# A change to a kernel

A Trainium2 kernel in raw Bass. Each change is traced through the code before it is run; then its result is given, and at the end why.

## The inputs

From the reference program:

~~~python
kernel_name = 'mk_gnn_ffn_d2_gnn_r8_13be2c'
~~~

The reference program's inputs, by name, type and shape:

~~~text
x: float32 [2500, 1024]
src: int32 [40000]
dst: int32 [40000]
edge_weight: float32 [40000]
L0_gnn_W: float32 [1024, 1024]
L0_ffn_ln1_g: float32 [1024]
L0_ffn_ln1_b: float32 [1024]
L0_ffn_w1: float32 [512, 1024]
L0_ffn_b1: float32 [512]
L0_ffn_ln2_g: float32 [512]
L0_ffn_ln2_b: float32 [512]
L0_ffn_w2: float32 [1024, 512]
L0_ffn_b2: float32 [1024]
L1_gnn_W: float32 [4, 1024, 256]
L1_gnn_a_l: float32 [4, 256]
L1_gnn_a_r: float32 [4, 256]
L1_ffn_router_w: float32 [1024, 8]
L1_ffn_router_b: float32 [8]
L1_ffn_sw1: float32 [1024, 256]
L1_ffn_sb1: float32 [256]
L1_ffn_sw2: float32 [256, 1024]
L1_ffn_sb2: float32 [1024]
L1_ffn_rw1: float32 [8, 1024, 256]
L1_ffn_rb1: float32 [8, 256]
L1_ffn_rw2: float32 [8, 256, 1024]
L1_ffn_rb2: float32 [8, 1024]
~~~

## The kernel

This version passes the check below. Parts that the changes do not touch are left out, as marked.

~~~python
from contextlib import ExitStack
import concourse.bass as bass
from concourse import mybir
F32 = mybir.dt.float32
F32R = mybir.dt.float32r
BF16 = mybir.dt.bfloat16
I32 = mybir.dt.int32
U32 = mybir.dt.uint32
ALU = mybir.AluOpType
ACT = mybir.ActivationFunctionType
AX = mybir.AxisListType
P = 128
N_NODES = 2500
N_EDGES = 40000
D = 1024
KD = D // P
HALF = 512
EPS = 1e-5
# ... lines 19 to 21 left out
EP, EC = 125, 320
GT = 2
NG = (N_EDGES + NT * (GT * P - 1)) // (GT * P)
NE = NG * GT
# ... lines 26 to 28 left out
HEADS = 4
HF = D // HEADS
SLOPE = 0.2
BIG = 1e30
FAR = 1e6
NATIVE = 3
AHEAD = 4
EXPERTS = 8
EH = 256
TOPK = 2
NPAIR = NT * TOPK
PG = (N_NODES * TOPK + EXPERTS * (GT * P - 1)) // (GT * P)
PG += PG % 2
PT = PG * GT
# ... lines 43 to 50 left out
PRODUCTS = 6 * KD
EL_LEAD = 40
Z_FIRST = 80
# ... lines 54 to 59 left out
RING = 6
# ... lines 61 to 69 left out
    def done(self, ins):
        ins.then_inc(self.sem, 1)
        self.n = self.n + 1
    def link(self, ins):
        self.done(ins)
        self.eng.wait_ge(self.sem, self.n)
def at_least(eng, sem, value):
    if not isinstance(value, int) or value > 0:
        eng.wait_ge(sem, value)
class Item:
    def __init__(self, j, unroll, off):
        self.j, self.unroll, self.off = j, unroll, off
        self.i = j * unroll + off
    def buf(self, count):
        return self.off % count
    def turn(self, count):
        return self.j * (self.unroll // count) + self.off // count
# ... lines 87 to 90 left out
        def item(lag):
            if (first and b < lag) or (last and b >= lag):
                return None
            return Item(j, unroll, b - lag)
# ... lines 95 to 118 left out
    def sb(self, name, shape, dt=F32):
        return self.ctx.enter_context(self.nc.sbuf_tensor(name, shape, dt))
# ... lines 121 to 134 left out
        sb, sem = a.sb, a.sem
# ... lines 136 to 573 left out
def gather_groups(nc, pool, r, g, table):
    for i in range(NG):
        at_least(pool, r.multiplied, i - 3)
        for q in range(GT):
            slot = i % 4 * GT + q
            pool.indirect_dma_start(
                out=r.rows[:, slot, :], out_offset=None, in_=table,
                in_offset=bass.IndirectOffsetOnAxis(ap=g.src[:, i * GT + q:i * GT + q + 1], axis=0),
            ).then_inc(r.gathered[slot], 16)
def stage_first_graph(nc, g):
    with ExitStack() as ctx:
        a = Alloc(nc, ctx)
        r = Named(
            rows=a.sb("g0_rows", [P, 4 * GT, D]),
            gathered=[a.sem(f"g0_gathered{k}") for k in range(4 * GT)],
            **{s: a.sem(f"g0_{s}") for s in ("multiplied", "pace")})
        share = a.sb("g0_share", [P, 4, P])
        goes = a.sb("g0_goes", [P, 4, P], F32R)
        scaled_hi, scaled_lo = a.sb("g0_scaled_hi", [P, 2, D], F32R), a.sb("g0_scaled_lo", [P, 2, D], F32R)
        sums = a.psum("g0_sums", [P, 4, 2, HALF])
        share_ready, added, scaled_ready, split_ready = (
            a.sem(f"g0_{n}") for n in ("share_ready", "added", "scaled_ready", "split_ready"))
# ... lines 596 to 601 left out
        def _(act):
            s = nc.scalar
            def body(item, b):
                it = item(2)
                if it:
                    k, m = it.buf(4), it.buf(2)
                    act.wait_ge(r.gathered[k * GT + 1], (it.turn(4) + 1) * 16)
                    at_least(act, r.multiplied, it.i - 1)
                    act.sem_inc(r.pace, 1)
                    s.activation(scaled_hi[:, m, :], r.rows[:, k * GT + 1, :], ACT.Copy,
                                 scale=g.weight[:, bass.ds(it.i * GT + 1, 1)]).then_inc(scaled_ready, 1)
            in_steps(act, NG, 4, body, lead=2)
        @block.tensor
        def _(pe):
            def body(item, b):
                it = item(3)
                if it:
# ... lines 619 to 621 left out
                    pe.wait_ge(r.gathered[k * GT], (it.turn(4) + 1) * 16)
# ... lines 623 to 630 left out
                    mm.then_inc(r.multiplied, 1)
            in_steps(pe, NG, 4, body, lead=2)
        @block.vector
        def _(dve):
            v = nc.vector
            def body(item, b):
                it = item(2)
                if it:
# ... lines 639 to 641 left out
                    dve.sem_inc(r.pace, 1)
# ... lines 643 to 647 left out
                if it:
                    tile = dve.value_load(g.ntile[0:1, bass.ds(it.i, 1)], min_val=0, max_val=NT - 1)
                    to = x_flat[:, bass.ds(tile * D, D)]
                    dve.wait_ge(r.multiplied, it.i + 1)
                    at_least(dve, added, it.i)
                    v.tensor_tensor(to, to, sums[:, it.buf(4)].rearrange("p h n -> p (h n)"), ALU.add).then_inc(added, 1)
                it = item(0)
                if it:
                    k = it.buf(4)
                    at_least(dve, r.multiplied, it.i - 3)
                    dve.sem_inc(r.pace, 1)
                    v.tensor_scalar(share[:, k, :], g.iota1[:], g.place[:, bass.ds(it.i * GT, 1)],
                                    g.weight[:, bass.ds(it.i * GT, 1)], ALU.is_equal, ALU.mult)
                    v.tensor_scalar(goes[:, k, :], g.iota1[:], g.place[:, bass.ds(it.i * GT + 1, 1)], None,
                                    ALU.is_equal).then_inc(share_ready, 1)
            in_steps(dve, NG, 4, body, lead=2)
def stage_first_ffn(nc, g):
    with ExitStack() as ctx:
        a = Alloc(nc, ctx)
        sb = lambda n, s, dt=F32: a.sb(f"f0_{n}", s, dt)
# ... lines 668 to 678 left out
        rows = sb("rows", [P, 2, D])
# ... lines 680 to 712 left out
        def _(pool):
# ... lines 714 to 716 left out
            for s in range(STEPS):
                n = tile_of(s, 1)
                if n is not None:
                    pool.wait_ge(rows_ready, n + 1)
                    q.tensor_tensor(rows[:, n % 2, :], rows[:, n % 2, :], gain1[:], ALU.mult).then_inc(rows_scaled, 1)
# ... lines 722 to 730 left out
        def _(pe):
# ... lines 732 to 734 left out
            for c in range(KD):
                for k in range(2):
                    mm = t.matmul(h1[:, 0, :], shift1_parts[:, k, c:c + 1].to_broadcast([P, P]), t1[:, c, :],
                                  start=c == 0 and k == 0, stop=c == KD - 1 and k == 1)
            mm.then_inc(bias_summed, 1)
            def second_shift():
                pe.wait_ge(t2_ready, 1)
                for h in range(2):
                    for c in range(KH):
                        for k in range(2):
                            mm = t.matmul(h2[:, 0, h, :], shift2_parts[:, k, c:c + 1].to_broadcast([P, P]),
                                          t2[:, c, h * HALF:(h + 1) * HALF], start=c == 0 and k == 0,
                                          stop=c == KH - 1 and k == 1)
                mm.then_inc(bias_summed, 1)
            for s in range(STEPS):
# ... lines 750 to 760 left out
                if n is not None:
# ... lines 762 to 767 left out
                    for c in range(KD):
                        for m, part in enumerate((hi, lo)):
                            mm = t.matmul(h1[:, k, :], part[:, k, c, :], t1[:, c, :], start=c == 0 and m == 0,
                                          stop=c == KD - 1 and m == 1)
                    mm.then_inc(h1_ready, 1)
# ... lines 773 to 782 left out
                if n is not None:
# ... lines 784 to 787 left out
                    for h in range(2):
                        for c in range(KH):
                            for m, part in enumerate((hi2, lo2)):
                                mm = t.matmul(h2[:, k, h, :], part[:, k, c, :], t2[:, c, h * HALF:(h + 1) * HALF],
                                              start=c == 0 and m == 0, stop=c == KH - 1 and m == 1)
                    mm.then_inc(h2_ready, 1)
        @block.scalar
        def _(act):
            s_ = nc.scalar
            s_.copy(t1[:].rearrange("p c n -> p (c n)"), g.t1[:].rearrange("p c n -> p (c n)")).then_inc(t1_ready, 1)
            def high(s):
                n = tile_of(s, 2)
                if n is not None:
                    act.wait_ge(turned_ready, n + 1)
                    at_least(act, h1_ready, n - 1)
                    s_.copy(hi[:, n % 2].rearrange("p k n -> p (k n)"),
                            turned[:].rearrange("p h n -> p (h n)")).then_inc(hi_ready, 1)
            for s in range(STEPS):
                if s <= 3:
                    high(s)
                for k, (first, end, at) in enumerate(FIRST_NORM):
                    if at == s:
                        act.wait_ge(mv_ready, end)
                        s_.activation(std[:, first:end], mv[:, first:end, 1], ACT.Sqrt, bias=eps_eps[:, 0:1],
                                      scale=1.0 + EPS).then_inc(std_ready, 1)
                for k, (first, end, at) in enumerate(SECOND_NORM):
                    if at == s:
                        act.wait_ge(mv2_ready, end)
                        s_.activation(std2[:, first:end], mv2[:, first:end, 1], ACT.Sqrt,
                                      bias=g.eps[:, 0:1]).then_inc(std2_ready, 1)
                n = tile_of(s, 0)
                if n is not None:
                    act.wait_ge(rstd_ready, 1 + max(k for k in range(len(FIRST_NORM)) if FIRST_NORM[k][0] <= n))
                    at_least(act, turned_ready, n - 1)
                    s_.activation(rows[:, n % 2, :], g.x_all[:, n, :], ACT.Identity, bias=nmr[:, n:n + 1],
                                  scale=rstd[:, n:n + 1]).then_inc(rows_ready, 1)
# ... lines 824 to 830 left out
                if n is not None:
# ... lines 832 to 835 left out
                    s_.activation(rows2[:, n % 2, :], hidden[:, n, :], ACT.Identity, bias=nmr2[:, n:n + 1],
                                  scale=rstd2[:, n:n + 1]).then_inc(rows2_ready, 1)
# ... lines 838 to 845 left out
        def _(dve):
# ... lines 847 to 853 left out
            def scales(first, end, mv, std, rstd, nmr, ready):
                st.link(v.reciprocal(rstd[:, first:end], std[:, first:end]))
                v.scalar_tensor_tensor(out=nmr[:, first:end], in0=mv[:, first:end, 0], scalar=-1.0,
                                       in1=rstd[:, first:end], op0=ALU.mult, op1=ALU.mult).then_inc(ready, 1)
# ... lines 858 to 930 left out
def attention_turns():
    left = NT * PRODUCTS - Z_FIRST
    spread = NE - BATCHES[-1]
    done = Z_FIRST
    yield None, range(0, Z_FIRST)
    for n in range(NE):
        upto = Z_FIRST + min(left, left * (n + 1) // spread)
        yield n, range(done, upto)
        done = upto
def stage_attention(nc, g):
    with ExitStack() as ctx:
        a = Alloc(nc, ctx)
        sb = lambda n, s, dt=F32: a.sb(f"t_{n}", s, dt)
# ... lines 944 to 956 left out
        apart = sb("apart", [P, 8, P], F32R)
# ... lines 958 to 964 left out
        PAIRS, SC = NT // GT, 4 * HEADS
# ... lines 966 to 985 left out
        def _(sp):
# ... lines 987 to 993 left out
            for t in range(NT):
                sp.wait_ge(z_kept, 2 * t + 2)
                sp.dma_start(g.z1[t * P:(t + 1) * P, :], zout[:, t % 2, :]).then_inc(stored[t % 2], 16)
# ... lines 997 to 1000 left out
        def _(pool):
            q = nc.gpsimd
            pool.wait_ge(el_stored, 16)
            for n in range(NE):
                at_least(pool, taken, n - EL_LEAD)
                q.indirect_dma_start(
                    out=g.edge_el[:, n, :], out_offset=None, in_=g.el,
                    in_offset=bass.IndirectOffsetOnAxis(ap=g.src[:, n:n + 1], axis=0),
                ).then_inc(el_in[BATCH_OF[n]], 16)
        @block.tensor
        def _(pe):
# ... lines 1012 to 1021 left out
            def score_pair(i):
# ... lines 1023 to 1026 left out
                for c in range(KD):
                    for m, part in enumerate((pair_hi, pair_lo)):
                        mm = t.matmul(masked[0:SC, k, 0:GT * P], g.att[:, c, :], part[:, k, c, :],
                                      start=c == 0 and m == 0, stop=c == KD - 1 and m == 1)
                mm.then_inc(scores_ready, 1)
# ... lines 1032 to 1050 left out
            def z_product(j):
                n, h, c, part = j // PRODUCTS, j // (PRODUCTS // 2) % 2, j // 3 % KD, j % 3
# ... lines 1053 to 1062 left out
                mm = t.matmul(z[:, h, :], left[:, k, c, :], right[:, c, h * HALF:(h + 1) * HALF],
                              start=c == 0 and part == 0, stop=c == KD - 1 and part == 2)
                if (j + 1) % (PRODUCTS // 2) == 0:
                    mm.then_inc(z_ready, 1)
                if j % PRODUCTS == PRODUCTS // 2 and n + 1 < NT:
                    turn_tile(n + 1, NT + n + 1)
            def turn_rows(b):
                pe.wait_ge(parts_ready, b + 1)
# ... lines 1071 to 1075 left out
            def mask_chunk(n):
# ... lines 1077 to 1079 left out
                pe.wait_ge(apart_ready, n + 1)
# ... lines 1081 to 1096 left out
        def _(act):
            s = nc.scalar
            def high(n, count):
                act.wait_ge(turned_ready, count + 1)
                if count < NT:
                    at_least(act, scores_ready, n // GT - 1)
                    s.copy(pair_hi[:, n // GT % 2, :, n % GT * P:(n % GT + 1) * P],
                           bank_of(count)[:].rearrange("p h (c n) -> p (h c) n", n=P)).then_inc(hi_ready, 1)
                else:
                    at_least(act, z_ready, 2 * (n - 1))
                    s.copy(hi[:, n % 2].rearrange("p k n -> p (k n)"),
                           bank_of(count)[:].rearrange("p h n -> p (h n)")).then_inc(hi_ready, 1)
            def normed(n):
                s.activation(g.x_all[:, n, :], g.x_all[:, n, :], ACT.Identity, bias=nmr[:, n:n + 1],
                             scale=rstd[:, n:n + 1]).then_inc(xn_odd, 1)
            s.activation(std[:], g.node_mv[:, :, 1], ACT.Sqrt, bias=g.eps[:, 0:1]).then_inc(std_ready, 1)
# ... lines 1113 to 1120 left out
            for k in range(KD // 2):
                if k == 1:
                    high(0, NT)
# ... lines 1124 to 1130 left out
            def set_apart(n):
                at_least(act, masked_ready, n - 7)
                s.activation(apart[:, n % 8, :], g.iota1[:], ACT.Square,
                             bias=minus_place[:, n:n + 1]).then_inc(apart_ready, 1)
            def rows(b):
# ... lines 1136 to 1140 left out
            for n, products in attention_turns():
# ... lines 1142 to 1144 left out
                else:
                    if n in COPY_BEFORE:
                        rows(COPY_BEFORE[n])
                    if n + ahead < NE:
                        set_apart(n + ahead)
                for j in products:
                    if j % PRODUCTS == PRODUCTS // 2 and j // PRODUCTS + 1 < NT:
                        high(j // PRODUCTS + 1, NT + j // PRODUCTS + 1)
# ... lines 1153 to 1155 left out
        def _(dve):
# ... lines 1157 to 1182 left out
            for k, (n, count) in enumerate(BLOCKS):
# ... lines 1184 to 1204 left out
            v.memset(g.sums[:], 0.0)
# ... lines 1206 to 1210 left out
            for h in range(1, HEADS):
                ins = v.tensor_scalar(never[:, h, :], g.ident[:], -BIG, None, ALU.mult)
            ins.then_inc(pick_ready, 1)
            def parts(b):
# ... lines 1215 to 1219 left out
                whole = edges.rearrange("p n h -> p h n")
                st.link(v.tensor_scalar(far[:, 0:size], g.place[:, chunks], 0.0, -FAR, ALU.is_equal, ALU.mult))
                st.link(v.tensor_tensor(edges, edges, far[:, 0:size].unsqueeze(2).to_broadcast([P, size, HEADS]), ALU.add))
                st.link(v.tensor_copy(el_parts[:, b % 2, :, 0, 0:size], whole))
                v.tensor_tensor(el_parts[:, b % 2, :, 1, 0:size], whole, el_parts[:, b % 2, :, 0, 0:size].bitcast(F32),
                                ALU.subtract).then_inc(parts_ready, 1)
            def take(n):
                dve.wait_ge(masked_ready, n + 1)
                q = n % GT
                v.tensor_reduce(largest[:, q, :], masked[:, n % 3, :].rearrange("p (h n) -> p h n", h=HEADS), AX.X,
                                ALU.max).then_inc(taken, 1)
                if q == GT - 1:
                    tile = dve.value_load(g.ntile[0:1, n // GT:n // GT + 1], min_val=0, max_val=NT - 1)
                    to = by_flat[:, bass.ds(tile * HEADS, HEADS)]
                    dve.wait_ge(taken, n + 1)
                    for i in range(GT):
                        st.link(v.tensor_tensor(to, to, largest[:, i, :], ALU.max))
            for n, products in attention_turns():
                if n is not None:
                    if n in SPLIT_BEFORE:
                        parts(SPLIT_BEFORE[n])
                    take(n)
                for j in products:
                    if j % PRODUCTS == PRODUCTS // 2:
                        m = j // PRODUCTS
                        if m + 1 < NT:
                            low(m + 1, NT + m + 1)
                        dve.wait_ge(turned_ready, min(NT + m + 2, 2 * NT))
                        v.memset(g.x_all[:, m, :], 0.0)
            er, shift = g.scores[:, :, HEADS:2 * HEADS], by_node[:]
            st.link(v.tensor_tensor(shift, shift, er, ALU.add))
            v.scalar_tensor_tensor(out=g.scores[:, :, 0:HEADS], in0=shift, scalar=SLOPE, in1=shift, op0=ALU.mult,
                                   op1=ALU.max)
def stage_second_graph(nc, g):
    with ExitStack() as ctx:
        a = Alloc(nc, ctx)
        r = Named(
            rows=a.sb("g1_rows", [P, 4 * GT, D]),
# ... lines 1258 to 1266 stand in the diff
        of_node, score = a.sb("g1_of_node", [P, AHEAD * GT, 2 * HEADS]), a.sb("g1_score", [P, AHEAD * GT, HEADS])
        share = a.sb("g1_share", [P, 2, HEADS + 1, P])
        scaled_hi, scaled_lo = a.sb("g1_scaled_hi", [P, 2, D], F32R), a.sb("g1_scaled_lo", [P, 2, D], F32R)
        of_edge_banks = a.psum("g1_of_edge", [P, 2, HALF])
# ... lines 1271 to 1280 stand in the diff
        totals_flat = g.sums[:].rearrange("p t h -> p (t h)")
        parts_flat = parts[:].rearrange("p t a h -> p (t a h)")
        SCORED, SCALED, SUMMED, KEPT = AHEAD + 1, AHEAD + 2, AHEAD + 3, AHEAD + 4
        block = ctx.enter_context(nc.Block())
# ... lines 1285 to 1329 stand in the diff
                    tile = act.value_load(g.ntile[0:1, bass.ds(it.i, 1)], min_val=0, max_val=NT - 1)
                    s.copy(node[:, it.buf(4)].rearrange("p a h -> p (a h)"),
                           parts_flat[:, bass.ds(tile * 4 * HEADS, 4 * HEADS)]).then_inc(node_ready, 1)
                it = item(SCALED)
                if it:
                    k, m, f = it.buf(4), it.buf(2), it.buf(2 * AHEAD)
                    act.wait_ge(r.gathered[k * GT + 1], (it.turn(4) + 1) * 16)
                    act.wait_ge(factor_ready, it.turn(AHEAD) + 1)
                    act.wait_ge(goes_ready, it.i + 1)
                    at_least(act, r.multiplied, it.i - 1)
                    for h in range(NATIVE):
                        cols = slice(h * HF, (h + 1) * HF)
# ... lines 1342 to 1348 stand in the diff
                it = item(SCORED)
                if it and it.off % AHEAD == 0:
                    f = it.buf(2 * AHEAD)
                    act.wait_ge(score_ready, it.turn(AHEAD) + 1)
                    at_least(act, r.multiplied, it.i - AHEAD)
                    s.activation(factor[:, f:f + AHEAD].rearrange("p k q h -> p (k q h)"),
                                 score[:].rearrange("p q h -> p (q h)"), ACT.Exp).then_inc(factor_ready, 1)
            in_steps(act, NG, 2 * AHEAD, body, lead=2)
        @block.tensor
# ... lines 1358 to 1407 stand in the diff
        def _(dve):
# ... lines 1409 to 1415 stand in the diff
            flat_score = score[:].rearrange("p q h -> p (q h)")
            def body(item, b):
                it = item(KEPT)
                if it:
                    m = it.buf(2)
                    tile = dve.value_load(g.ntile[0:1, bass.ds(it.i, 1)], min_val=0, max_val=NT - 1)
                    to, tot = flat[:, bass.ds(tile * D, D)], totals_flat[:, bass.ds(tile * HEADS, HEADS)]
                    dve.wait_ge(r.multiplied, it.i + 1)
                    at_least(dve, added, it.i)
                    v.tensor_tensor(tot, tot, totals[:, m, 0:HEADS], ALU.add)
                    v.tensor_tensor(to, to, sums[:, m].rearrange("p h n -> p (h n)"), ALU.add).then_inc(added, 1)
                new, old = item(SCORED), item(SCALED)
                it = new if new and new.off % AHEAD == 0 else None
                if it:
                    f = it.buf(2 * AHEAD)
                    dve.wait_ge(of_edge_ready, it.i + AHEAD)
                    st.done(v.tensor_reduce(of_node[:], of_edge[:, f // AHEAD].rearrange("p k q (a h) -> p (k q) h a", a=2),
                                            AX.X, ALU.add))
                if new:
                    at_least(dve, r.multiplied, new.i - 3)
                    dve.sem_inc(r.pace, 1)
                    v.tensor_scalar(goes[:, new.buf(4), 0, :], g.iota1[:], g.place[:, bass.ds(new.i * GT, 1)], None,
                                    ALU.is_equal)
                if it:
                    at_least(dve, factor_ready, it.turn(AHEAD))
                    dve.wait_ge(v_done, st.n)
                    st.done(v.tensor_tensor(score[:], g.edge_el[:, bass.ds(it.i * GT, AHEAD * GT), :],
                                            of_node[:, :, HEADS:2 * HEADS], ALU.add))
                if new:
                    v.tensor_scalar(goes[:, new.buf(4), 1, :], g.iota1[:], g.place[:, bass.ds(new.i * GT + 1, 1)], None,
                                    ALU.is_equal).then_inc(goes_ready, 1)
                if it:
                    dve.wait_ge(v_done, st.n)
                    st.done(v.scalar_tensor_tensor(out=flat_score, in0=flat_score, scalar=SLOPE, in1=flat_score,
                                                   op0=ALU.mult, op1=ALU.max))
                if old:
                    k, m, f = old.buf(4), old.buf(2), old.buf(2 * AHEAD)
# ... lines 1453 to 1460 stand in the diff
                if old:
                    dve.wait_ge(scaled_ready, old.i + 1)
                    for h in range(NATIVE):
                        cols = slice(h * HF, (h + 1) * HF)
                        ins = v.scalar_tensor_tensor(out=scaled_lo[:, m, cols], in0=r.rows[:, k * GT + 1, cols],
                                                     scalar=factor[:, f, 1, h:h + 1],
                                                     in1=scaled_hi[:, m, cols].bitcast(F32), op0=ALU.mult,
                                                     op1=ALU.subtract)
                    ins.then_inc(split_ready, 1)
            in_steps(dve, NG, 2 * AHEAD, body, st, 6, lead=2)
def split_vector(v, low, whole, high, ready):
    v.tensor_tensor(low, whole, high.bitcast(F32), ALU.subtract).then_inc(ready, 1)
def expert_hidden(t, out, w_hi, w_lo, x_hi, x_lo):
    for m in range(EH // P):
        cols = slice(m * P, (m + 1) * P)
        mm = split_products(t, out[:, m * GT * P:(m + 1) * GT * P], lambda c: (w_hi[:, c, cols], w_lo[:, c, cols]),
                            lambda c: (x_hi[:, c, :], x_lo[:, c, :]), KD)
    return mm
def expert_output(t, out, h_hi, h_lo, w_hi, w_lo, q):
    tokens = slice(q * P, (q + 1) * P)
    for h in range(2):
        cols = slice(h * HALF, (h + 1) * HALF)
        mm = split_products(t, out[:, h, :], lambda m: (h_hi[:, m, tokens], h_lo[:, m, tokens]),
                            lambda m: (w_hi[:, m, cols], w_lo[:, m, cols]), EH // P)
    return mm
def stage_shared_expert(nc, g):
    with ExitStack() as ctx:
        a = Alloc(nc, ctx)
        sb = lambda n, s, dt=F32: a.sb(f"s_{n}", s, dt)
        w1_hi, w1_lo = sb("w1_hi", [P, KD, EH], F32R), sb("w1_lo", [P, KD, EH], F32R)
        w2_hi, w2_lo = sb("w2_hi", [P, 2, D], F32R), sb("w2_lo", [P, 2, D], F32R)
        rw, rw_parts = sb("rw", [P, KD, EXPERTS]), sb("rw_parts", [P, KD, 2 * EXPERTS], F32R)
        rw_hi, rw_lo = rw_parts[:, :, 0:EXPERTS], rw_parts[:, :, EXPERTS:2 * EXPERTS]
        bias1, bias2, router_b = sb("bias1", [P, 2]), sb("bias2", [P, D]), sb("router_b", [P, EXPERTS])
        x2, rows, kept = sb("x2", [P, 4, D]), sb("rows", [P, 2, GT, D]), sb("kept", [P, NT // GT, GT * P])
        raw_of = kept[:].rearrange("p i n -> p (i n)")[:, 0:GT * D], rows[:, 1].rearrange("p q d -> p (q d)")
# ... lines 1497 to 1506 left out
        names = ("small_in w_high w_low v_done mv_ready std_ready rstd_ready rows_ready turned_ready hi_ready lo_ready "
                 "hidden_ready act_ready split_ready y_ready y_added logit_ready logit_kept logits_turned x3_ready shifted").split()
# ... lines 1509 to 1516 left out
        def _(sp):
# ... lines 1518 to 1533 left out
            for s in range(STEPS):
# ... lines 1535 to 1538 left out
                if i is not None:
                    sp.wait_ge(m.rows_ready, (i + 1) * GT)
                    sp.dma_start(g.xn3[i * GT * P:(i + 1) * GT * P, :].rearrange("(q p) d -> p q d", p=P),
                                 rows[:, i % 2]).then_inc(rows_out[i % 2], 16)
# ... lines 1543 to 1561 left out
        def _(pe):
            t = nc.tensor
            def turn(i, q):
                n = i * GT + q
                pe.wait_ge(m.rows_ready, n + 1)
                at_least(pe, m.lo_ready, n)
                for c in range(KD):
                    tr = t.transpose(turned[:, c // 4, (c % 4) * P:(c % 4 + 1) * P], rows[:, i % 2, q, c * P:(c + 1) * P],
                                     g.ident[:])
                tr.then_inc(m.turned_ready, 1)
            def output(i, q):
# ... lines 1573 to 1577 left out
                for h in range(2):
                    cols = slice(h * HALF, (h + 1) * HALF)
                    mm = split_products(t, y[:, q, h, :], h_part, lambda c: (w2_hi[:, c, cols], w2_lo[:, c, cols]), 2)
                mm.then_inc(m.y_ready, 1)
            for s in range(STEPS):
# ... lines 1583 to 1589 left out
                for q in range(GT):
                    i = pair_of(s, 2)
                    if i is not None:
                        turn(i, q)
# ... lines 1594 to 1597 left out
                if i is not None:
# ... lines 1599 to 1603 left out
                    for c in range(2):
                        cols = slice(c * P, (c + 1) * P)
                        mm = split_products(t, hidden[:, c, :], lambda k: (w1_hi[:, k, cols], w1_lo[:, k, cols]),
                                       lambda k: (hi[:, k, :], lo[:, k, :]), KD)
                    mm.then_inc(m.hidden_ready, 1)
# ... lines 1609 to 1611 left out
                    for k in range(KD):
                        t.matmul(logits[parts, 0:GT * P], rw_parts[:, k, :], hi[:, k, :], start=k == 0, stop=False)
                        mm = t.matmul(logits[0:EXPERTS, 0:GT * P], rw_hi[:, k, :], lo[:, k, :], start=False, stop=k == KD - 1)
                    mm.then_inc(m.logit_ready, 1)
        @block.scalar
        def _(act):
            s_ = nc.scalar
            def high(i, q):
                act.wait_ge(m.turned_ready, i * GT + q + 1)
                at_least(act, m.logit_ready, i)
                s_.copy(hi[:, :, q * P:(q + 1) * P], turned[:].rearrange("p h (c n) -> p (h c) n", n=P)).then_inc(m.hi_ready, 1)
            def normed(i, q):
# ... lines 1624 to 1630 left out
                s_.activation(rows[:, i % 2, q, :], g.x_all[:, n, :], ACT.Identity, bias=nmr[:, n:n + 1],
                              scale=rstd[:, n:n + 1]).then_inc(m.rows_ready, 1)
# ... lines 1633 to 1636 left out
            for s in range(STEPS):
                for q in range(GT):
# ... lines 1639 to 1642 left out
                    if i is not None:
                        if q == 0:
                            act.wait_ge(m.mv_ready, (i + 1) * GT)
                            s_.activation(std[:, i * GT:(i + 1) * GT], mv[:, i * GT:(i + 1) * GT, 1], ACT.Sqrt,
                                          bias=g.eps[:, 0:1]).then_inc(m.std_ready, 1)
# ... lines 1648 to 1653 left out
                if i is not None:
                    act.wait_ge(m.hidden_ready, i + 1)
                    for c in range(2):
                        at_least(act, m.split_ready, 2 * (i - 1) + c + 1)
                        s_.activation(act_out[:, c, :], hidden[:, c, :], ACT.Gelu, bias=bias1[:, c:c + 1]).then_inc(m.act_ready, 1)
# ... lines 1659 to 1661 left out
        def _(dve):
            v = nc.vector
            st = Steps(dve, m.v_done)
            def sums(n):
                dve.wait_ge(x2_in[n % 4], (n // 4 + 1) * 16)
                for h in range(HEADS):
                    cols = slice(h * HF, (h + 1) * HF)
                    ins = v.scalar_tensor_tensor(out=g.x_all[:, n, cols], in0=g.x_all[:, n, cols],
                                                 scalar=inverse[:, n * HEADS + h:n * HEADS + h + 1],
                                                 in1=x2[:, n % 4, cols], op0=ALU.mult, op1=ALU.add)
                ins.then_inc(m.x3_ready, 1)
# ... lines 1673 to 1748 left out
def stage_route(nc, g):
    with ExitStack() as ctx:
        a = Alloc(nc, ctx)
        sb = lambda n, s, dt=F32: a.sb(f"r_{n}", s, dt)
        in_flight = sb("in_flight", [P, NT * D - EXPERTS * KD * EH])
        NEAR = 2 * GT
        SPARE = EXPERTS * NEAR
# ... lines 1756 to 1788 left out
        STEP = 8
        PAIR_STEPS = NPAIR // STEP
        ORDER = (0, *range(PAIR_STEPS, ALL // STEP), *range(1, PAIR_STEPS))
# ... lines 1792 to 1815 left out
        def _(act):
# ... lines 1817 to 1819 left out
            for c in range(NPAIR):
                for k in range(2):
                    nc.scalar.activation(at_pair[:, c, 1 + k, :], is_col[:, c, :], ACT.Copy,
                                         scale=prob_parts[:, k, c:c + 1].bitcast(F32)).then_inc(probs_placed, 1)
        @block.tensor
        def _(pe):
# ... lines 1826 to 1834 left out
            for n, m in enumerate(ORDER):
# ... lines 1836 to 1838 left out
                for c in range(m * STEP, (m + 1) * STEP):
                    last = n == len(ORDER) - 1 and c == (m + 1) * STEP - 1
                    if m < PAIR_STEPS:
                        mm = t.matmul(sorted_pairs[:, 0:3 * PT], at_row[:, c, :],
                                      at_pair[:, c].rearrange("p a n -> p (a n)"), start=c == 0, stop=last)
                    else:
                        mm = t.matmul(sorted_pairs[:, 0:PT], at_row[:, c, :], at_spare[:, c - NPAIR, :], start=False,
                                      stop=last)
            mm.then_inc(pairs_sorted, 1)
        @block.vector
        def _(dve):
# ... lines 1850 to 1878 left out
            for b in range(EXPERTS):
                ins = v.tensor_scalar(in_bucket[:, b, :], bucket[:], float(b), 0.0, ALU.is_equal, ALU.add,
# ... lines 1881 to 1915 left out
            sums = spare_ranks[:, 0:SPARE].rearrange("p (e c) -> p e c", c=NEAR)
# ... lines 1917 to 1937 left out
            for m in ORDER:
                first = m * STEP
# ... lines 1940 to 1946 left out
                v.tensor_tensor(at_row[:, first:first + STEP, :], iota_r[:].unsqueeze(1).to_broadcast([P, STEP, P]),
                                row[:, first:first + STEP].unsqueeze(2).to_broadcast([P, STEP, P]),
                                ALU.is_equal).then_inc(rows_ready, 1)
# ... lines 1950 to 1962 left out
def stage_experts(nc, g):
    with ExitStack() as ctx:
        a = Alloc(nc, ctx)
        sb = lambda n, s, dt=F32: a.sb(f"e_{n}", s, dt)
# ... lines 1967 to 1970 left out
        rows = g.shared[:].rearrange("p (k q d) -> p k q d", k=2, q=GT)
# ... lines 1972 to 1981 left out
        gathered = [[a.sem(f"e_gathered{k}{q}") for q in range(GT)] for k in range(2)]
# ... lines 1983 to 1986 left out
        def _(sp):
            sp.wait_ge(g.late_out, 32)
            for i in range(PG):
                e = sp.value_load(g.expert[0:1, i:i + 1], min_val=0, max_val=EXPERTS - 1)
                at_least(sp, m.w2_low, 2 * (i - 1))
                sp.dma_start(raw2[:, i % 2, :].rearrange("p (m n) -> p m n", m=2),
                             g.rw2.rearrange("e (m p) n -> p (e m) n", p=P)[:, bass.ds(e * 2, 2), :]).then_inc(raw2_in[i % 2], 16)
# ... lines 1994 to 2000 left out
        def _(pool):
            def body(item):
                it = item(0)
                if it:
                    k = it.i % 2
                    at_least(pool, m.turned_ready, (it.i - 1) * GT)
                    for q in range(GT):
                        n = it.i * GT + q
                        pool.indirect_dma_start(
                            out=rows[:, k, q, :], out_offset=None, in_=g.xn3,
                            in_offset=bass.IndirectOffsetOnAxis(ap=g.sorted_token[:, n:n + 1], axis=0),
                        ).then_inc(gathered[k][q], 16)
                it = item(2)
                if it:
                    if it.i == 0:
                        pool.wait_ge(g.late_out, 32)
                    for q in range(GT):
# ... lines 2018 to 2020 left out
                        pool.indirect_dma_start(
                            out=g.out, out_offset=bass.IndirectOffsetOnAxis(ap=g.sorted_token[:, n:n + 1], axis=0),
                            in_=y_out[:, it.i % 2, q, :], in_offset=None, compute_op=ALU.add).then_inc(y_added, 16)
# ... lines 2024 to 2026 left out
        def _(pe):
            t = nc.tensor
            def output(i, q):
# ... lines 2030 to 2037 left out
                mm.then_inc(m.y_ready, 1)
            def body(item):
                for q in range(GT):
                    it = item(1)
                    if it:
                        k = it.i % 2
                        n = it.i * GT + q
                        pe.wait_ge(gathered[k][q], (it.i // 2 + 1) * 16)
# ... lines 2046 to 2066 left out
        def _(act):
            s = nc.scalar
            def first_high(i, e, part):
                at_least(act, m.hidden_ready, 2 * i)
                s.copy(w1_hi[:, part * PART:(part + 1) * PART, :].rearrange("p c f -> p (c f)"),
                       g.raw1_all[:, bass.ds(e * KD * EH + part * PART * EH, PART * EH)]).then_inc(m.w1_high, 1)
# ... lines 2073 to 2077 left out
            def scaled(i, q):
                n = i * GT + q
                act.wait_ge(m.y_kept, n + 1)
                s.activation(y_out[:, i % 2, q, :], y_out[:, i % 2, q, :], ACT.Copy,
                             scale=g.sorted_prob[:, n:n + 1]).then_inc(m.y_scaled, 1)
# ... lines 2083 to 2086 left out
            def body(item):
# ... lines 2088 to 2103 left out
                if it:
# ... lines 2105 to 2107 left out
                    s.copy(bias1[:, k, :], all_bias1[:, bass.ds(e * 2, 2)]).then_inc(m.bias1_ready, 1)
                    act.wait_ge(m.bias1_ready, it.i + 1)
                    for c in range(2):
                        act.wait_ge(m.hidden_ready, 2 * it.i + c + 1)
                        at_least(act, m.split_ready, 2 * (it.i - 1) + c + 1)
                        s.activation(act_out[:, c, :], hidden[:, c, 0:GT * P], ACT.Gelu, bias=bias1[:, k, c:c + 1]).then_inc(m.act_ready, 1)
            in_turn(PG, body, 2)
        @block.vector
        def _(dve):
            v = nc.vector
            st = Steps(dve, m.v_done)
            def first_low(i, e, part):
                dve.wait_ge(m.w1_high, 2 * i + part + 1)
# ... lines 2121 to 2178 left out
def build(nc, x, src, dst, edge_weight, W0, ln1_g, ln1_b, w1, b1, ln2_g, ln2_b, w2, b2, W1, a_l, a_r,
# ... lines 2180 to 2191 left out
    with ExitStack() as ctx:
# ... lines 2193 to 2196 left out
        g.src = a.sb("edge_src", [P, NE], I32)
# ... lines 2198 to 2202 left out
        g.unit, g.scale = a.sb("unit", [P, 2]), a.sb("scale", [P, 2])
# ... lines 2204 to 2211 left out
        g.sums = shared[:, ends[0]:ends[1]].rearrange("p (t h) -> p t h", t=NT)
# ... lines 2213 to 2219 left out
        with nc.sbuf_tensor("x_all", [P, NT, D], F32) as x_all:
# ... lines 2221 to 2252 left out
~~~

## The check

Each version is built for the chip and then run in the instruction-level simulator with its race detector on. The run must end, and the outputs must be finite and agree with the reference within bounds. A version can fail by a data race, a semaphore race, a deadlock, NaN or inf, wrong values, a read of memory that it has not written, or a refusal by the build. The simulator fills memory that was never written with NaN and refuses most reads of bytes that still belong to an earlier tile.

## Change 1, to the kernel above

~~~diff
--- before.py
+++ after.py
@@ -1258,9 +1258,10 @@
             gathered=[a.sem(f"g1_gathered{k}") for k in range(4 * GT)],
             **{s: a.sem(f"g1_{s}") for s in ("multiplied", "pace")})
         goes = a.sb("g1_goes", [P, 4, GT, P], F32R)
-        comes = a.sb("g1_comes", [P, 4, GT, P], F32R)
+        comes = a.sb("g1_comes", [P, 2 * AHEAD, GT, P], F32R)
+        apart = a.sb("g1_apart", [P, AHEAD * GT * P])
         place_of = a.sb("g1_place_of", [P, 2, AHEAD * GT * P], BF16)
-        lanes, lane = a.sb("g1_lanes", [P, P]), a.sb("g1_lane", [P, 1])
+        lanes, minus_lane, one = a.sb("g1_lanes", [P, P]), a.sb("g1_minus_lane", [P, 1]), a.sb("g1_one", [P, 1])
         parts = a.sb("g1_parts", [P, NT, 2, 2 * HEADS], F32R)
         node = a.sb("g1_node", [P, 4, 2, 2 * HEADS], F32R)
         factor = a.sb("g1_factor", [P, 2 * AHEAD, GT, HEADS])
@@ -1271,10 +1272,10 @@
         of_edge = of_edge_banks[:, :, 0:AHEAD * GT * 4 * HEADS].rearrange("p b (k q n) -> p b k q n", k=AHEAD, q=GT)
         place_in = [a.sem(f"g1_place_in{k}") for k in range(2)]
         sums, totals = a.psum("g1_sums", [P, 2, 2, HALF]), a.psum("g1_totals", [P, 2, HALF])
-        (lane_ready, parts_ready, goes_ready, comes_ready, node_ready, of_edge_ready, score_ready, factor_ready,
+        (apart_ready, parts_ready, goes_ready, comes_ready, node_ready, of_edge_ready, score_ready, factor_ready,
          share_v, share_a, scaled_ready, split_ready, added, v_done) = (
             a.sem(f"g1_{n}") for n in (
-                "lane_ready", "parts_ready", "goes_ready", "comes_ready", "node_ready", "of_edge_ready",
+                "apart_ready", "parts_ready", "goes_ready", "comes_ready", "node_ready", "of_edge_ready",
                 "score_ready", "factor_ready", "share_v", "share_a", "scaled_ready",
                 "split_ready", "added", "v_done"))
         flat = g.x_all[:].rearrange("p t d -> p (t d)")
@@ -1285,45 +1286,25 @@
         @block.sync
         def _(sp):
             for j in range(NG // AHEAD):
-                at_least(sp, comes_ready, AHEAD * (j - 1))
+                at_least(sp, apart_ready, j - 1)
                 rows = g.place_rows[j * AHEAD * GT:(j + 1) * AHEAD * GT, :].rearrange("n p -> (n p)")
                 sp.dma_start(place_of[:, j % 2, :], rows.partition_broadcast(P)).then_inc(place_in[j % 2], 16)
         @block.gpsimd
         def _(pool):
-            q = nc.gpsimd
-            def gather(i):
-                at_least(pool, r.multiplied, i - 3)
-                for c in range(GT):
-                    slot = i % 4 * GT + c
-                    q.indirect_dma_start(
-                        out=r.rows[:, slot, :], out_offset=None, in_=g.z1,
-                        in_offset=bass.IndirectOffsetOnAxis(ap=g.src[:, i * GT + c:i * GT + c + 1], axis=0),
-                    ).then_inc(r.gathered[slot], 16)
-            def come(i):
-                if i >= NG:
-                    return
-                if i % AHEAD == 0:
-                    pool.wait_ge(place_in[i // AHEAD % 2], (i // AHEAD // 2 + 1) * 16)
-                at_least(pool, of_edge_ready, i - 3)
-                at = i % AHEAD * GT * P
-                q.tensor_scalar(comes[:, i % 4].rearrange("p q n -> p (q n)"),
-                                place_of[:, i // AHEAD % 2, at:at + GT * P], lane[:, 0:1], None,
-                                ALU.is_equal).then_inc(comes_ready, 1)
-            for i in range(NG):
-                gather(i)
-                if i == 0:
-                    pool.wait_ge(lane_ready, 1)
-                if i < AHEAD:
-                    come(2 * i)
-                    come(2 * i + 1)
-                else:
-                    come(i + AHEAD)
+            gather_groups(nc, pool, r, g, g.z1)
         @block.scalar
         def _(act):
             s = nc.scalar
             act.wait_ge(parts_ready, 1)
             def body(item, b):
                 it = item(0)
+                if it and it.off % AHEAD == 0:
+                    k = it.buf(2 * AHEAD)
+                    act.wait_ge(place_in[k // AHEAD], (it.j + 1) * 16)
+                    at_least(act, comes_ready, it.turn(AHEAD))
+                    act.sem_inc(r.pace, 1)
+                    s.activation(apart[:], place_of[:, k // AHEAD, :], ACT.Square,
+                                 bias=minus_lane[:, 0:1]).then_inc(apart_ready, 1)
                 if it:
                     at_least(act, of_edge_ready, it.i - 3)
                     act.sem_inc(r.pace, 1)
@@ -1342,7 +1323,18 @@
                         ins = s.activation(scaled_hi[:, m, cols], r.rows[:, k * GT + 1, cols], ACT.Copy,
                                            scale=factor[:, f, 1, h:h + 1])
                     ins.then_inc(scaled_ready, 1)
-                    for n, q, h in ((1, 0, 1), (2, 0, 2), (3, 0, 3), (4, 1, NATIVE)):
+                it = item(0)
+                if it and it.off % AHEAD == 0:
+                    k = it.buf(2 * AHEAD)
+                    act.wait_ge(apart_ready, it.turn(AHEAD) + 1)
+                    at_least(act, of_edge_ready, it.i - AHEAD)
+                    act.sem_inc(r.pace, 1)
+                    s.activation(comes[:, k:k + AHEAD].rearrange("p k q n -> p (k q n)"), apart[:], ACT.Relu,
+                                 bias=one[:, 0:1], scale=-1.0).then_inc(comes_ready, 1)
+                it = item(SCALED)
+                if it:
+                    k, m, f = it.buf(4), it.buf(2), it.buf(2 * AHEAD)
+                    for n, q, h in ((2, 0, 2), (3, 0, 3), (4, 1, NATIVE)):
                         ins = s.activation(share[:, m, n, :], goes[:, k, q, :].bitcast(F32), ACT.Copy,
                                            scale=factor[:, f, q, h:h + 1])
                     ins.then_inc(share_a, 1)
@@ -1358,50 +1350,50 @@
         def _(pe):
             t = nc.tensor
             parts_of = ((0, HALF), (HALF, NATIVE * HF))
-            def high(it, c):
+            def split(it, c, part, stop):
                 first, last = parts_of[c]
-                t.matmul(sums[:, it.buf(2), c, 0:last - first], goes[:, it.buf(4), 1, :], scaled_hi[:, it.buf(2), first:last],
-                         start=True, stop=False)
-            def whole(it, h, n, q, start, stop):
+                return t.matmul(sums[:, it.buf(2), c, 0:last - first], goes[:, it.buf(4), 1, :],
+                                part[:, it.buf(2), first:last], start=False, stop=stop)
+            def whole(it, h, n, q, start):
                 t.matmul(sums[:, it.buf(2), h // 2, h % 2 * HF:(h % 2 + 1) * HF], share[:, it.buf(2), n, :],
-                         r.rows[:, it.buf(4) * GT + q, h * HF:(h + 1) * HF], start=start, stop=stop)
+                         r.rows[:, it.buf(4) * GT + q, h * HF:(h + 1) * HF], start=start, stop=False)
             def body(item, b):
                 it = item(SUMMED)
                 if it:
                     k, m = it.buf(4), it.buf(2)
                     pe.wait_ge(goes_ready, it.i + 1)
+                    at_least(pe, added, it.i - 1)
+                    for q in range(GT):
+                        t.matmul(totals[:, m, 0:HEADS], goes[:, k, q, :].bitcast(F32),
+                                 factor[:, it.buf(2 * AHEAD), q, :], start=q == 0, stop=q == GT - 1)
+                    pe.wait_ge(share_v, it.i + 1)
+                    pe.wait_ge(r.gathered[k * GT], (it.turn(4) + 1) * 16)
+                    whole(it, 0, 0, 0, True)
+                    whole(it, 1, 1, 0, False)
+                    pe.wait_ge(share_a, it.i + 1)
+                    pe.wait_ge(r.gathered[k * GT + 1], (it.turn(4) + 1) * 16)
+                    whole(it, NATIVE, HEADS, 1, True)
+                    whole(it, NATIVE, NATIVE, 0, False)
+                    whole(it, 2, 2, 0, False)
                     pe.wait_ge(scaled_ready, it.i + 1)
-                    at_least(pe, added, it.i - 1)
-                    high(it, 0)
+                    for c in range(2):
+                        split(it, c, scaled_hi, False)
                 it = item(1)
                 if it:
-                    pe.wait_ge(comes_ready, it.i + 1)
+                    pe.wait_ge(comes_ready, it.turn(AHEAD) + 1)
                     pe.wait_ge(node_ready, it.i + 1)
                     if it.off % AHEAD == 0:
                         at_least(pe, score_ready, it.turn(AHEAD) - 1)
                     for q in range(GT):
-                        mm = t.matmul(of_edge[:, it.buf(2 * AHEAD) // AHEAD, it.buf(AHEAD), q, :], comes[:, it.buf(4), q, :],
+                        mm = t.matmul(of_edge[:, it.buf(2 * AHEAD) // AHEAD, it.buf(AHEAD), q, :],
+                                      comes[:, it.buf(2 * AHEAD), q, :],
                                       node[:, it.buf(4)].rearrange("p a h -> p (a h)"), start=True, stop=True)
                     mm.then_inc(of_edge_ready, 1)
                 it = item(SUMMED)
                 if it:
-                    k, m = it.buf(4), it.buf(2)
-                    pe.wait_ge(share_a, it.i + 1)
-                    pe.wait_ge(r.gathered[k * GT + 1], (it.turn(4) + 1) * 16)
-                    pe.wait_ge(r.gathered[k * GT], (it.turn(4) + 1) * 16)
-                    whole(it, NATIVE, HEADS, 1, True, False)
-                    whole(it, NATIVE, NATIVE, 0, False, True)
-                    high(it, 1)
-                    pe.wait_ge(share_v, it.i + 1)
-                    for h in range(NATIVE):
-                        whole(it, h, h, 0, False, False)
                     pe.wait_ge(split_ready, it.i + 1)
-                    for c, (first, last) in enumerate(parts_of):
-                        t.matmul(sums[:, m, c, 0:last - first], goes[:, k, 1, :], scaled_lo[:, m, first:last],
-                                 start=False, stop=True)
-                    for q in range(GT):
-                        mm = t.matmul(totals[:, m, 0:HEADS], goes[:, k, q, :].bitcast(F32),
-                                      factor[:, it.buf(2 * AHEAD), q, :], start=q == 0, stop=q == GT - 1)
+                    for c in range(2):
+                        mm = split(it, c, scaled_lo, True)
                     mm.then_inc(r.multiplied, 1)
             in_steps(pe, NG, 2 * AHEAD, body, lead=2)
         @block.vector
@@ -1409,7 +1401,9 @@
             v = nc.vector
             st = Steps(dve, v_done)
             st.link(v.tensor_tensor(lanes[:], g.ident[:], g.iota1[:], ALU.mult))
-            v.tensor_reduce(lane[:], lanes[:], AX.X, ALU.add).then_inc(lane_ready, 1)
+            st.link(v.tensor_reduce(minus_lane[:], lanes[:], AX.X, ALU.add))
+            st.done(v.tensor_scalar(minus_lane[:], minus_lane[:], -1.0, None, ALU.mult))
+            st.done(v.memset(one[:], 1.0))
             st.link(v.tensor_copy(parts[:, :, 0, :], g.scores[:]))
             v.tensor_tensor(parts[:, :, 1, :], g.scores[:], parts[:, :, 0, :].bitcast(F32),
                             ALU.subtract).then_inc(parts_ready, 1)
@@ -1453,8 +1447,10 @@
                     dve.wait_ge(goes_ready, old.i + 1)
                     dve.wait_ge(factor_ready, old.turn(AHEAD) + 1)
                     at_least(dve, r.multiplied, old.i - 1)
-                    v.tensor_scalar(share[:, m, 0, :], goes[:, k, 0, :].bitcast(F32), factor[:, f, 0, 0:1], None,
-                                    ALU.mult).then_inc(share_v, 1)
+                    for h in range(2):
+                        ins = v.tensor_scalar(share[:, m, h, :], goes[:, k, 0, :].bitcast(F32), factor[:, f, 0, h:h + 1],
+                                              None, ALU.mult)
+                    ins.then_inc(share_v, 1)
                 if it:
                     dve.wait_ge(v_done, st.n)
                     v.tensor_tensor(score[:], score[:], of_node[:, :, 0:HEADS], ALU.subtract).then_inc(score_ready, 1)
~~~

### Trace

1. Hunks in order.
 - Buffers: `comes` grows from 4 to 2*AHEAD = 8 slots. `apart` (F32, 1024 per partition) is new. `lane` becomes `minus_lane` and `one`.
 - Semaphores: `lane_ready` goes and `apart_ready` comes.
 - sync: the `place_of` reuse wait moves to `apart_ready`.
 - gpsimd: `come` is removed and `gather_groups` is used.
 - scalar: Square into `apart` and Relu into `comes`. `share` n=1 leaves this engine.
 - tensor: the SUMMED products are reordered. `totals` moves to the front, the start/stop flags change, and `comes_ready` is counted per four groups.
 - vector: set-up of `minus_lane` and `one`; `share` n=0 and n=1.

2. Space: `comes` adds 4*2*128*4 = 4096 B per partition and `apart` 4096 B. The stage total cannot be formed from the printed lines, so nothing is claimed from it.

3. Set-up on vector. The reduce is linked, so its wait precedes the in-place multiply by -1. The multiply and the memset of `one` are `done`, and the following `st.link(tensor_copy)` waits for all of `st.n` before the instruction that raises `parts_ready`. ACT begins with `act.wait_ge(parts_ready, 1)`. Both bias operands are therefore written before their first read. The loop still has three `st.done` per four groups, six per eight, matching the 6 passed to `in_steps`.

4. Is the one-hot right? Square gives (place - lane)^2 and Relu(1 - that) gives 1 on a match and 0 otherwise, since the differences are integers. `iota1` starting at one and padding at zero are suggested by `g.place == 0` giving -FAR; padding then matches no lane. BF16 holds 0..128 exactly. The values hold.

5. `place_of` and `apart`. DMA j=2 rewrites half 0 after `apart_ready >= 1`, which is the Square that read DMA 0's bytes. ACT at off=0 waits `place_in[0] >= 16*(j+1)`, and off=4 waits on `place_in[1]`; each counts one DMA per eight groups. The next increment needs the Square after that wait, so no two DMAs share a count in flight. `apart` turn t waits `comes_ready >= t`, the previous reader, and Relu waits `apart_ready >= t+1`. These close.

6. `comes` slots. Group 8 writes slots 0..3 after `of_edge_ready >= 4`, when items 0..3 have been read. PE item 5 waits `comes_ready >= 2`. Item 175, the last if NG = 176 (22 trips of eight), uses slot 7 and waits for 44. Both sides agree.

7. Could ACT and PE deadlock? At step b, ACT's node copy needs `of_edge_ready >= b-3`, produced by PE step b-3. That PE step sums item b-10, whose `scaled_ready` and `share_a` come from ACT step b-4. ACT's SCALED item b-6 needs `goes_ready` from DVE step b-1 and `multiplied >= b-7` from PE step b-1, which needs ACT step b-2 and DVE step b-2. No cycle appears.

8. PSUM flags. In bank c=0, `whole(it,0,0,0,True)` clears the bank's bits and writes columns 0..255; `whole(it,1,...,False)` finds clear bits in 256..511 and overwrites. In bank c=1, head 3 starts at columns 256..511, a second product adds, and head 2 overwrites 0..255. The split products then add. Head 3 never receives `stop=True`; the Trainium skill's PSUM page says last_mm has no observable effect on the chip. Reuse of the sums and totals pair is covered by `added >= it.i-1`. The arithmetic closes.

9. `share` n=1 is now written on DVE after `multiplied >= old.i-1`, and PE waits `share_v >= it.i+1` before `whole(it, 1, 1, ...)`. Heads 2, 3 and the q=1 product follow `share_a`. These close.

10. The moved `totals` product reads `factor[:, it.buf(2 * AHEAD), q, :]`. Who orders it after the Exp? In the old order it followed `scaled_ready`, `share_a`, `share_v` and `split_ready`, whose producers had waited on `factor_ready`. Before it now stand only `goes_ready >= it.i+1` and `added >= it.i-1`.

11. First trip, item 0, PE step 7. `goes_ready >= 1` comes from DVE step 5 (SCORED lag 5), inside the `if new` block, before `score` has even been through its leaky maximum. `added >= -1` emits no wait. The Exp into `factor[0:4]` is ACT step 5, after `score_ready >= 1`, which DVE raises still later in its step 5.

12. Does an earlier PE wait supply the order? PE step 6 handles item(1) = 5: `comes_ready >= 2` is raised in ACT step 4, and `node_ready >= 6` by the node copy near the top of ACT step 5, ahead of the Exp at its end. PE's wait on `score_ready` becomes positive only at item 8, step 9. The DVE set-up lines contain no write of `factor`. Thus PE may read `factor[0]` while or before ACT writes it, and the short PE path makes that likely.

13. Middle trip, item 40, PE step 47. `goes_ready >= 41` is DVE step 45. `added >= 39` is the KEPT add at the top of DVE step 46, before that step's `factor_ready` wait for item 40. The preceding PE step took `split_ready >= 40`, through `scaled_ready >= 40` in ACT step 45, which stands before the Exp of the group. `node_ready >= 46` is also before it. The same gap opens at every item with off 0 or 4. For items 41..43, the previous item's `share_a` already implies that group's Exp.

14. The reverse direction, Exp overwriting slots read by `totals` eight groups earlier, waits `multiplied >= it.i-AHEAD` and is safe. Only the read-after-write edge is gone.

15. Ranking: the missing edge between ACT's Exp write of `factor` and PE's `totals` read exists on every schedule and is met at item 0. Stale or NaN totals would be its consequence, and unwritten bytes are a second reading of the same event. The forecast is that the race detector reports the unordered pair.

Verdict before the run: it fails with a data race (chance of passing: 5 in 100).

### Result

The version failed with a data race.

~~~text
RaceCondition: Single-core race (core 0)
READ(g1_factor) without proper synchronization with prior op WRITE(g1_factor) which is Activation instruction #1125, but this READ is only synchronized with Activation instructions through #1124.
Prior Instruction I-20923 : ACT Activation wait:S[g1_score_ready]>=1 out=[dt.float32@g1_factor_set:[[64, 128], [1, 32]]] in=[dt.float32@g1_score_set:[[32, 128], [1, 32]], 0, 1, 0] func=ActivationFunctionType.Exp  update:S[g1_factor_ready]++1
Current Instruction I-21946 :  PE Matmult wait:S[g1_goes_ready]>=1 out=[dt.float32@g1_totals_set:[[1024, 128], [1, 4]]] in=[dt.float32@g1_factor_set:[[64, 128], [1, 4]], dt.float32@g1_goes_set:[[1024, 128], [1, 128]]] start_tensor_calc=True stop_tensor_calc=False tile_size=(128, 128) tile_position=(0, 0) 
~~~

## Trying a fix

Steps 10 to 12 found this fault: I-21946 is the `totals` matmul behind `g1_goes_ready>=1`, and I-20923 is the Exp, ACT instruction #1125, with PE ordered only through #1124. PE must wait for the group's `factor_ready` count before `totals`; waiting there preserves the moved product order.

~~~diff
--- before.py
+++ after.py
@@ -1364,4 +1364,5 @@
                     pe.wait_ge(goes_ready, it.i + 1)
                     at_least(pe, added, it.i - 1)
+                    pe.wait_ge(factor_ready, it.turn(AHEAD) + 1)
                     for q in range(GT):
                         t.matmul(totals[:, m, 0:HEADS], goes[:, k, q, :].bitcast(F32),
~~~

Group t raises `factor_ready` to t+1, exactly the new wait. Item 4t reaches PE at step 4t+7; its Exp is ACT step 4t+5 and needs edge products only through PE step 4t+4, so no cycle arises. Later increments follow the counted ones on ACT. No space is added. The remaining risk is a hidden fault, chiefly the simulator's treatment of head 3 without a stop flag; a pass is more likely. Chance of passing: 88 in 100.

The patched version passed the check.

The passing run confirms that the reported pair is ordered and that no second fault shows in the check; the patched version was not run on a chip. The patch cures the fault. It gives up only the start of `totals` before its group's Exp, and keeps the rest of the change. Placing `totals` after `pe.wait_ge(share_v, it.i + 1)` should also do, since DVE waits on `factor_ready` before raising it; that placement was not run.

## Why change 1 failed

The deciding rule comes from the Trainium skill's architecture overview: engines run in parallel and are ordered only by semaphores. Before the change `totals` came last, behind waits whose producers had themselves waited for the Exp. A chip would be exposed too: PE could take bytes of `factor` that are unwritten or eight groups old. Whether the timing does so was not run.

The trace in hindsight. The forecast was right. Steps 10 to 12 decided it, and they hold: they found the moved read, its missing wait at item 0, and the node copy ahead of the Exp.

Recounted: with 20 node tiles, likely since the line of `NT` is left out, NG is 45100 // 256 = 176 and item 175 waits for 44.

Step 2 left the space total open; the build of both versions settles it. Step 4 guessed the contents of `iota1` and the padding from `g.place`, and step 8 noted that the change leaves head 3 without `stop=True`; the patched version keeps both, so the check accepts them. Step 12's "likely" timing was not run.

To carry over. When an instruction is moved ahead of waits on one engine's queue, list for each operand which of those waits carried its producer's write, and check the first trip and the first item of each batch, where no earlier item's wait covers it.
